# A change to a kernel

A Trainium2 kernel in Tile for eight cores. Each change is traced through the code before it is run; then its result is given, and at the end why.

## The inputs

From the reference program:

~~~python
kernel_name = 'mk_prb_d2_jaxref_r8_d37282'
~~~

The reference program's inputs, by name, type and shape, before any split over the cores:

~~~text
L0_attn_x: bfloat16 [2, 512, 256]
L0_attn_wq_idx: bfloat16 [256, 2048]
L0_attn_wk_idx: bfloat16 [256, 128]
L0_attn_w_iw: bfloat16 [256, 16]
L0_attn_wq: bfloat16 [256, 2048]
L0_attn_wk: bfloat16 [256, 128]
L0_attn_wv: bfloat16 [256, 128]
L0_attn_wo: bfloat16 [2048, 256]
L0_ffn_w_router: bfloat16 [256, 8]
L0_ffn_w_gate: bfloat16 [8, 256, 512]
L0_ffn_w_up: bfloat16 [8, 256, 512]
L0_ffn_w_down: bfloat16 [8, 512, 256]
L1_attn_A_log: bfloat16 [256, 16]
L1_attn_D_skip: bfloat16 [256]
L1_attn_W_x: bfloat16 [256, 96]
L1_attn_W_dt: bfloat16 [64, 256]
L1_attn_b_dt: bfloat16 [256]
L1_ffn_w_gate: bfloat16 [256, 1024]
L1_ffn_w_up: bfloat16 [256, 1024]
L1_ffn_w_down: bfloat16 [1024, 256]
~~~

## The kernel

This version passes the check below.

~~~python
import numpy as np
import ml_dtypes
import concourse.bass as bass
import concourse.tile as tile
from concourse import mybir
F32 = mybir.dt.float32
BF = mybir.dt.bfloat16
H16 = mybir.dt.float16
ALU = mybir.AluOpType
ACTF = mybir.ActivationFunctionType
GRP = [list(range(8))]
NEG = -1.0e30
CAP = 56
def input_shard_spec():
    return {
        "L0_attn_x": ("core_a", None, None),
        "L1_attn_A_log": (("core_b", "hbm"), None),
        "L1_attn_W_dt": (None, ("core_b", "hbm")),
        "L1_attn_b_dt": (("core_b", "hbm"),),
    }
def _tables():
    p = np.arange(128)
    eye = np.eye(128, dtype=np.float32)
    cbf = np.concatenate([eye, NEG * eye], 1).astype(ml_dtypes.bfloat16)
    sumsel = (p[:, None] // 16 == np.arange(8)[None]).astype(np.float32)
    fold = (p[:, None] % 32 == np.arange(32)[None]).astype(np.float32)
    c16 = np.concatenate([eye, sumsel, fold], 1).astype(np.float16)
    grp = (p[:, None] // 32 == np.arange(4)[None]).astype(np.float32)
    eye = np.concatenate([eye, np.tile(fold, (1, 4)), grp], 1)
    j, r, i = np.meshgrid(np.arange(4), np.arange(4), np.arange(32), indexing="ij")
    key = (128 * j + 4 * i + r).reshape(-1)
    mask = np.stack([(key[None] > (4 * p + rr)[:, None]) for rr in range(4)]).astype(ml_dtypes.bfloat16)
    par = np.stack([np.broadcast_to(np.arange(2) == r % 2, (128, 2)) for r in range(4)]).astype(ml_dtypes.bfloat16)
    mask = np.concatenate([mask, par], 2)
    before = (p[:, None] < p[None]).astype(np.float32)
    slots = np.broadcast_to(np.arange(1, CAP + 1, dtype=np.float32), (128, CAP))
    disp = np.concatenate([before, slots], 1).astype(np.float16)
    ids = np.zeros((4, 128, 2, 2, 128), np.float16)
    for dg in range(4):
        for c in range(64):
            d = 64 * dg + c
            for th in range(2):
                ids[dg, d % 128, th, d // 128, 64 * th + c] = 1.0
    return cbf, c16, eye, mask, ids.reshape(4, 128, 512), disp
def kernel(tc, ins, outs):
    nc = tc.nc
    out = outs[0]
    v, s, g, t_, sy = nc.vector, nc.scalar, nc.gpsimd, nc.tensor, nc.sync
    cbf_d, c16_d, eye_d, mask_d, ids_d, disp_d = [nc.inline_tensor(a, name=f"tab{i}") for i, a in enumerate(_tables())]
    from contextlib import ExitStack, nullcontext
    with ExitStack() as st:
        W = st.enter_context(tc.sbuf_pool(name="w", bufs=1))
        A = st.enter_context(tc.sbuf_pool(name="a", bufs=1))
        R = st.enter_context(tc.sbuf_pool(name="rot", bufs=4))
        PS = st.enter_context(tc.psum_pool(name="ps", bufs=3))
        PM = st.enter_context(tc.psum_pool(name="pm", bufs=3))
        PA = st.enter_context(tc.psum_pool(name="pa", bufs=1))
        E = mybir.EngineType
        st.enter_context(tc.manual_schedule(engines={E.PE, E.Activation, E.DVE, E.SP}))
        chain = [None]
        nc_engines = mybir.ALL_ENGINES
        def pool(f):
            if chain[0] is None:
                chain[0] = f().ins
            else:
                with tc.issue_after(chain[0]):
                    r = f()
                chain[0] = r.ins
            return chain[0]
        def share(dst, src, stream, **pat):
            with tc.issue_after(chain[0]) if chain[0] is not None else nullcontext():
                with tc.collective(replica_groups=GRP, shared_outs=[dst], sems=1, stream=stream) as cc:
                    (sem,) = cc.sems
                    inc = cc.remote_dma_broadcast_einops(dst, src, remote_sem=sem, **pat)
                    chain[0] = [i for i in nc.cur_bb.bb.instructions[-40:] if isinstance(i, mybir.InstRemoteDMABroadcastHostgenTriggerAnt)][-1]
                    cc.wait_inc(sem, inc, acquire=[dst])
        def ps(name, shape=(128, 512), dt=F32):
            return PS.tile(list(shape), dt, name=name, tag="mm")
        def pm(name, shape=(128, 512), dt=F32):
            return PM.tile(list(shape), dt, name=name, tag="mo")
        def mm(o, l, r, start, stop, **k):
            return t_.matmul(o, lhsT=l, rhs=r, start=start, stop=stop, **k)
        def kpn(nm):
            return ins[nm][:, :].rearrange("(k p) n -> p k n", p=128)
        xball = W.tile([128, 4, 256], BF, name="xball")
        xsrc = ins["L0_attn_x"][0].rearrange("(p r) d -> p r d", r=4)
        sy.dma_start(out=xball[:, 0:2], in_=xsrc[:, 0:2])
        s.dma_start(out=xball[:, 2:4], in_=xsrc[:, 2:4])
        s.preload_act_table_set("natural_log_exp_and_others")
        r_v = v.snap(v.partition_id() % 4)
        eye32 = W.tile([128, 260], F32, name="eye32")
        s.dma_start(out=eye32[:], in_=eye_d[:, :])
        c16 = W.tile([128, 168], H16, name="c16")
        sy.dma_start(out=c16[:], in_=c16_d[:, :])
        wsm = W.tile([128, 2, 24], BF, name="wsm")
        s.dma_start(out=wsm[:, :, 0:16], in_=kpn("L0_attn_w_iw"))
        s.dma_start(out=wsm[:, :, 16:24], in_=kpn("L0_ffn_w_router"))
        wqi = W.tile([128, 2, 2048], BF, name="wqi")
        wkk = W.tile([128, 2, 384], BF, name="wkk")
        for q in range(4):
            sy.dma_start(out=wqi[:, :, q * 512:(q + 1) * 512], in_=kpn("L0_attn_wq_idx")[:, :, q * 512:(q + 1) * 512])
            if q == 1:
                sy.dma_start(out=wkk[:, :, 0:128], in_=kpn("L0_attn_wk_idx"))
        cbf = W.tile([128, 256], BF, name="cbf")
        sy.dma_start(out=cbf[:], in_=cbf_d[:, :])
        p_s = sy.snap(sy.partition_id())
        r_s = p_s % 4
        disp = W.tile([128, 128 + CAP], H16, name="disp")
        sy.dma_start(out=disp[:], in_=disp_d[:, :])
        c01p = W.tile([128, 514], BF, name="c01")
        c01 = c01p[:, 0:512]
        sy.dma_start(out=c01p[:], in_=mask_d[bass.ds(r_s, 1), :, :].squeeze(0))
        for q, nm in ((1, "L0_attn_wk"), (2, "L0_attn_wv")):
            sy.dma_start(out=wkk[:, :, q * 128:(q + 1) * 128], in_=kpn(nm))
        ident16 = c16[:, 0:128]
        identbf = cbf[:, 0:128]
        negid = cbf[:, 128:256]
        wxr = W.tile([128, 2, 2, 8, 16], BF, name="wxr")
        wxT = W.tile([64, 2, 128], BF, name="wxT")
        eps = W.tile([128, 1], F32, name="eps")
        zt = W.tile([128, 512], H16, name="zt")
        v.memset(zt[:], 0.0)
        v.memset(eps[:], 1e-5)
        ones = W.tile([128, 1], F32, name="ones")
        v.memset(ones[:], 1.0)
        def warm(n):
            o = ps("warm")
            for _ in range(n):
                mm(o[:], zt[:, 0:128], zt[:], True, True)
        warm(8)
        b4_t = t_.snap((t_.partition_id() // 4) * 4)
        pT = A.tile([128, 4, 4, 16, 32], BF, name="pT")
        vaug = A.tile([128, 4, 129], BF, name="vaug")
        wz = W.tile([128, 2, 2, 128], H16, name="wz")
        dmat = A.tile([128, 2, 256], H16, name="dmat")
        diag = A.tile([128, 4, 640], H16, name="diag")
        v.memset(diag[:], 0.0)
        def stats(src, mv):
            st6 = R.tile([128, 6], F32, name="st6", tag="st6")
            v.bn_stats(out=st6[:], in_=src)
            v.bn_aggr(out=mv, in_=st6[:])
        def rstd(var, n, nm):
            rs = R.tile([128, n], F32, name=nm + "r", tag=f"rs{n}")
            ve = R.tile([128, n], F32, name=nm + "e", tag=f"ve{n}")
            s.activation(ve[:], var, ACTF.Ln, bias=eps[:])
            s.activation(rs[:], ve[:], ACTF.Exp, scale=-0.5)
            return rs
        def norm(dst, src, mean, rs):
            v.tensor_scalar(out=dst, in0=src, scalar1=mean, scalar2=rs, op0=ALU.subtract, op1=ALU.mult)
        xo = A.tile([128, 256], BF, name="xo")
        xown = xball[:, bass.ds(r_v, 1), :].squeeze(1)
        mv1 = A.tile([128, 2], F32, name="mv1")
        stats(xown, mv1[:])
        rs1 = rstd(mv1[:, 1:2], 1, "ln1")
        mvb = A.tile([128, 4, 2], F32, name="mvb")
        rsb = []
        xn32 = A.tile([128, 256], F32, name="xn32")
        for q in range(2):
            for r in (2 * q, 2 * q + 1):
                stats(xball[:, r, :], mvb[:, r, :])
            if q == 0:
                rsb.append(rstd(mvb[:, 0:2, 1], 2, "lnb0"))
                norm(xn32[:], xown, mv1[:, 0:1], rs1[:])
        w32 = W.tile([128, 2, 24], F32, name="w32")
        v.tensor_copy(w32[:], wsm[:])
        tp = ps("tp", (128, 2, 128))
        for k in range(2):
            t_.transpose(tp[:, k, :], xn32[:, k * 128:(k + 1) * 128], eye32[:, 0:128])
        xnT = A.tile([128, 2, 128], H16, name="xnT")
        s.copy(out=xnT[:], in_=tp[:])
        xnT32 = A.tile([128, 2, 128], F32, name="xnT32")
        s.copy(out=xnT32[:], in_=tp[:])
        rsb.append(rstd(mvb[:, 2:4, 1], 2, "lnb1"))
        xnb = A.tile([128, 4, 256], H16, name="xnb")
        for r in range(4):
            norm(xnb[:, r, :], xball[:, r, :], mvb[:, r, 0:1], rsb[r // 2][:, r % 2:r % 2 + 1])
        def proj_mm(wt, q, nm, pool=None):
            o = (pool or ps)(nm)
            for hh in range(4):
                h = 4 * q + hh
                for k in range(2):
                    mm(o[:, hh * 128:(hh + 1) * 128], wt[:, k, h * 128:(h + 1) * 128], xnT[:, k, :], k == 0, k == 1)
            return o
        def evac(eng, dst, src):
            if eng == "s":
                s.copy(out=dst, in_=src)
            else:
                v.tensor_copy(dst, src)
        qiT = A.tile([128, 2048], H16, name="qiT")
        kiT = A.tile([128, 512], H16, name="kiT")
        def qi(q, eng):
            o = proj_mm(wqi, q, "qi", pm if q > 0 else ps)
            evac(
                eng,
                qiT[:, q * 512:(q + 1) * 512].rearrange("p (g h t) -> p g h t", g=4, h=4),
                o[:].rearrange("p (h g t) -> p g h t", h=4, g=4),
            )
        qi(0, "s")
        qi(1, "s")
        lg = PA.tile([128, 24], F32, name="lg", tag="pa0")
        for k in range(2):
            mm(lg[:], xnT32[:, k, :], w32[:, k, :], k == 0, k == 1)
        iw = A.tile([128, 24], F32, name="iw")
        v.tensor_copy(iw[:], lg[:])
        rw = A.tile([128, 16, 4], F32, name="rw")
        v.tensor_tensor(
            out=rw[:],
            in0=iw[:, 0:16].unsqueeze(2).broadcast_to([128, 16, 4]),
            in1=eye32[:, 256:260].unsqueeze(1).broadcast_to([128, 16, 4]),
            op=ALU.mult,
        )
        rt = iw[:, 16:24]
        mx = A.tile([128, 8], F32, name="mx")
        v.max(out=mx[:], in_=rt)
        ex = A.tile([128, 8], F32, name="ex")
        nmx = A.tile([128, 1], F32, name="nmx")
        xb = A.tile([128, 2, 512], H16, name="xb")
        for k in range(2):
            tq = ps("tq", (128, 4, 128), H16)
            for r in range(4):
                t_.transpose(tq[:, r, :], xnb[:, r, k * 128:(k + 1) * 128], ident16)
            dst = xb[:, k, :].rearrange("p (j r i) -> p r j i", j=4, r=4)
            src = tq[:].rearrange("p r (j i) -> p r j i", j=4)
            if k == 0:
                s.copy(out=dst, in_=src)
            else:
                v.tensor_copy(dst, src)
        v.tensor_scalar(out=nmx[:], in0=mx[:, 0:1], scalar1=-1.0, scalar2=None, op0=ALU.mult)
        o2 = proj_mm(wqi, 2, "qi", pm)
        evac("s", qiT[:, 1024:1536].rearrange("p (g h t) -> p g h t", g=4, h=4), o2[:].rearrange("p (h g t) -> p g h t", h=4, g=4))
        pw = PA.tile([128, 4, 4, 4], F32, name="pw", tag="pa1")
        mm(pw[:].rearrange("p q h g -> p (q h g)"), eye32[:, 128:256], rw[:].rearrange("p h g -> p (h g)"), True, True)
        pwm = A.tile([128, 4, 4, 4], F32, name="pwm")
        v.tensor_tensor(
            out=pwm[:].rearrange("p q h g -> p q g h"),
            in0=pw[:].rearrange("p q h g -> p q g h"),
            in1=eye32[:, 256:260].unsqueeze(1).unsqueeze(1).broadcast_to([128, 4, 4, 4]),
            op=ALU.mult,
        )
        iwp = A.tile([128, 4, 4], F32, name="iwp")
        v.tensor_reduce(out=iwp[:], in_=pwm[:].rearrange("p q h g -> p q g h"), axis=mybir.AxisListType.X, op=ALU.add)
        o = ps("ki")
        for k in range(2):
            mm(o[:], wkk[:, k, 0:128], xb[:, k, :], k == 0, k == 1)
        s.copy(out=kiT[:], in_=o[:])
        sel = A.tile([128, 8], H16, name="sel")
        v.tensor_scalar(out=sel[:], in0=rt, scalar1=mx[:, 1:2], scalar2=None, op0=ALU.is_ge)
        o3 = proj_mm(wqi, 3, "qi", pm)
        rk = PA.tile([128, 8], F32, name="rk", tag="pa1")
        mm(rk[:], disp[:, 0:128], sel[:], True, True)
        rkm = A.tile([128, 8], H16, name="rkm")
        v.scalar_tensor_tensor(out=rkm[:], in0=rk[:], scalar=1.0, in1=sel[:], op0=ALU.add, op1=ALU.mult)
        P = A.tile([128, 8, CAP], H16, name="P")
        v.tensor_tensor(
            out=P[:],
            in0=disp[:, 128:128 + CAP].unsqueeze(1).broadcast_to([128, 8, CAP]),
            in1=rkm[:].unsqueeze(2).broadcast_to([128, 8, CAP]),
            op=ALU.is_equal,
        )
        evac("s", qiT[:, 1536:2048].rearrange("p (g h t) -> p g h t", g=4, h=4), o3[:].rearrange("p (h g t) -> p g h t", h=4, g=4))
        exd = W.tile([128, 16, 8, 16], H16, name="exd")
        pool(lambda: g.tensor_copy(exd[:], ident16.rearrange("p (i d) -> p i d", d=8).unsqueeze(3).broadcast_to([128, 16, 8, 16])))
        wq = W.tile([128, 2, 2048], BF, name="wq")
        for q in range(4):
            sy.dma_start(out=wq[:, :, q * 512:(q + 1) * 512], in_=kpn("L0_attn_wq")[:, :, q * 512:(q + 1) * 512])
        wge = W.tile([128, 2, 512], BF, name="wge")
        sy.dma_start(out=wge[:], in_=ins["L0_ffn_w_gate"][bass.ds(p_s, 1), :, :].squeeze(0).rearrange("(k p) n -> p k n", p=128))
        wue = W.tile([128, 2, 512], BF, name="wue")
        sy.dma_start(out=wue[:], in_=ins["L0_ffn_w_up"][bass.ds(p_s, 1), :, :].squeeze(0).rearrange("(k p) n -> p k n", p=128))
        wde = W.tile([128, 4, 256], BF, name="wde")
        wo = W.tile([128, 16, 256], BF, name="wo")
        for q in range(4):
            pool(lambda: g.tensor_tensor(
                out=diag[:, q].rearrange("p (g c) -> p g c", g=4)[:, :, 0:32],
                in0=c16[:, 136:168].unsqueeze(1).broadcast_to([128, 4, 32]),
                in1=iwp[:, q].unsqueeze(2).broadcast_to([128, 4, 32]),
                op=ALU.mult,
            ))
        pool(lambda: g.memset(vaug[:, :, 128:129], 1.0))
        pool(lambda: g.memset(wz[:], 0.0))
        s.activation(ex[:], rt, ACTF.Exp, bias=nmx[:])
        xn16 = A.tile([128, 256], H16, name="xn16")
        pool(lambda: g.tensor_copy(xn16[:], xn32[:]))
        xdT = A.tile([128, 8, 2, CAP], H16, name="xdT")
        xall = A.tile([128, 8, 2 * CAP], H16, name="xall")
        def dispatch(k):
            o = pm("xd", (128, 8 * CAP))
            mm(o[:], xn16[:, k * 128:(k + 1) * 128], P[:].rearrange("p e s -> p (e s)"), True, True)
            s.copy(out=xdT[:, :, k, :], in_=o[:].rearrange("p (e s) -> p e s", e=8))
        kT = A.tile([128, 512], H16, name="kT")
        qT = A.tile([128, 2048], H16, name="qT")
        hT = A.tile([128, 4, 8 * CAP], BF, name="hT")
        v.tensor_copy(xo[:], xown)
        def qp(q, eng, pool=None):
            o = proj_mm(wq, q, "q", pool)
            evac(eng, qT[:, q * 512:(q + 1) * 512], o[:])
        ips = PA.tile([128, 512], F32, name="ips", tag="pa0")
        rls = {}
        banks = []
        for q in (0, 2):
            banks += [[(q, 3)], [(q, 0), (q, 2)], [(q, 1), (q + 1, 1)], [(q + 1, 0), (q + 1, 2)], [(q + 1, 3)]]
        def L(b):
            o = ps("L")
            off = 0
            for q, gt in banks[b]:
                n = 128 * gt + 128
                lq = qiT[:, (4 * q + gt) * 128:(4 * q + gt + 1) * 128]
                if b == 9:
                    o_ = pm("L2")
                    mm(o_[:, 256:512], lq, kiT[:, 256:512], True, True)
                    n = 256
                mm(o[:, off:off + n], lq, kiT[:, 0:n], True, True)
                off += n
            rl = R.tile([128, 512], H16, name="rl", tag="rl")
            if b == 9:
                rl2 = R.tile([128, 512], H16, name="rl2", tag="us")
                s.activation(rl[:, 0:256], o[:, 0:256], ACTF.Relu)
                v.tensor_scalar(out=rl2[:, 256:512], in0=o_[:, 256:512], scalar1=0.0, scalar2=None, op0=ALU.max)
                rls[10] = rl2
            elif b % 2 == 0:
                s.activation(rl[:], o[:], ACTF.Relu)
            else:
                v.tensor_scalar(out=rl[:], in0=o[:], scalar1=0.0, scalar2=None, op0=ALU.max)
            rls[b] = rl
        L(0)
        L(1)
        L(2)
        ov = pm("v")
        for j in range(4):
            for k in range(2):
                mm(ov[:, j * 128:(j + 1) * 128], xb[:, k, j * 128:(j + 1) * 128], wkk[:, k, 256:384], k == 0, k == 1)
        v.tensor_copy(vaug[:, :, 0:128], ov[:].rearrange("p (j d) -> p j d", j=4))
        mm(ips[:], negid, c01, True, False)
        for b in range(10):
            off = 0
            for q, gt in banks[b]:
                n = 128 * gt + 128
                for lo, hi in ((256, 512), (0, 256)) if b == 9 else ((0, n),):
                    mm(ips[:, lo:hi], diag[:, q, 128 * gt:128 * gt + 128], rls[10 if lo else b][:, off + lo:off + hi], False, b == 9 and lo == 0)
                off += n
            if b + 3 < 10:
                L(b + 3)
            if b == 1:
                comb = A.tile([128, 8], F32, name="comb")
                csum = A.tile([128, 1], F32, name="csum")
                crec = A.tile([128, 1], F32, name="crec")
                v.scalar_tensor_tensor(out=comb[:], in0=rt, scalar=mx[:, 1:2], in1=ex[:], op0=ALU.is_ge, op1=ALU.mult)
                v.tensor_reduce(out=csum[:], in_=comb[:], axis=mybir.AxisListType.X, op=ALU.add)
                v.reciprocal(out=crec[:], in_=csum[:])
                v.tensor_scalar(out=comb[:], in0=comb[:], scalar1=crec[:], scalar2=None, op0=ALU.mult)
                cw = A.tile([128, 2, 8], F32, name="cw")
                v.tensor_tensor(
                    out=cw[:],
                    in0=comb[:].unsqueeze(1).broadcast_to([128, 2, 8]),
                    in1=c01p[:, 512:514].unsqueeze(2).broadcast_to([128, 2, 8]),
                    op=ALU.mult,
                )
                dispatch(0)
            if b == 2:
                dispatch(1)
                share(xall[:], xdT[:].rearrange("p e k s -> p e (k s)"), "g1", rearrange="R p S f -> S p R f")
                Pc = A.tile([128, 8, 2, CAP], BF, name="Pc")
                for h in range(2):
                    pool(lambda: g.tensor_tensor(out=Pc[:, :, h, :], in0=P[:], in1=cw[:, h, :].unsqueeze(2).broadcast_to([128, 8, CAP]), op=ALU.mult))
                s.copy(out=wde[0:1, 0, 0:1], in_=xdT[0:1, 0, 1, 0:1])
                sy.dma_start(out=wde[:], in_=ins["L0_ffn_w_down"][bass.ds(p_s, 1), :, :].squeeze(0).rearrange("(k p) n -> p k n", p=128))
                for q in range(2):
                    sy.dma_start(out=wo[:, 8 * q:8 * q + 8, :], in_=ins["L0_attn_wo"][1024 * q:1024 * q + 1024, :].rearrange("(h p) n -> p h n", p=128))
                wx = W.tile([128, 2, 96], BF, name="wx")
                sy.dma_start(out=wx[:], in_=kpn("L1_attn_W_x"))
                wdt = W.tile([64, 64], BF, name="wdt")
                sy.dma_start(out=wdt[:], in_=ins["L1_attn_W_dt"][:, :])
                bdt = W.tile([128, 1], BF, name="bdt")
                for q in range(2):
                    sy.dma_start(out=bdt[q * 64:(q + 1) * 64, :], in_=ins["L1_attn_b_dt"][:].unsqueeze(1))
                alog = W.tile([128, 8], BF, name="alog")
                dsk = W.tile([128, 2], BF, name="dsk")
                with nc.allow_non_contiguous_dma(reason="tiny tables"):
                    sy.dma_start(out=alog[:], in_=ins["L1_attn_A_log"][:, :].rearrange("(i d) n -> (d n) i", i=8))
                    sy.dma_start(out=dsk[:], in_=ins["L1_attn_D_skip"][:].rearrange("(k p) -> p k", p=128))
                wg2 = W.tile([128, 2, 1024], BF, name="wg2")
                sy.dma_start(out=wg2[:], in_=kpn("L1_ffn_w_gate"))
                wu2 = W.tile([128, 2, 1024], BF, name="wu2")
                sy.dma_start(out=wu2[:], in_=kpn("L1_ffn_w_up"))
                ids = W.tile([128, 2, 2, 128], H16, name="ids")
                sy.dma_start(out=ids[:], in_=ids_d[bass.ds(r_s, 1), :, :].squeeze(0).rearrange("p (h k n) -> p h k n", h=2, k=2))
                wd2 = W.tile([128, 2, 4, 256], BF, name="wd2")
                sy.dma_start(out=wd2[:], in_=ins["L1_ffn_w_down"][:, :].rearrange("(h p j) n -> p h j n", p=128, j=4))
        m8 = A.tile([128, 4, 8], F32, name="m8")
        wk0 = A.tile([128, 512], F32, name="wk0")
        wk1 = A.tile([128, 512], F32, name="wk1")
        cur = ips
        for q in range(4):
            v.max(out=m8[:, q, :], in_=cur[:])
            if q < 3:
                nxt = wk0 if q % 2 == 0 else wk1
                v.match_replace(out=nxt[:], in_to_replace=m8[:, q, :], in_values=cur[:], imm_value=-3.0e38)
                cur = nxt
        m01 = A.tile([128, 512], BF, name="m01")
        v.scalar_tensor_tensor(out=m01[:], in0=ips[:], scalar=m8[:, 3, 7:8], in1=c01, op0=ALU.is_ge, op1=ALU.is_gt)
        s.preload_act_table_set("silu_and_others")
        def unit(ht, direct):
            og = pm("eg", (128, 8 * CAP))
            ou = pm("eu", (128, 8 * CAP))
            for o, wt in ((og, wge), (ou, wue)):
                for k in range(2):
                    mm(
                        o[:].rearrange("p (r s) -> p r s", r=8),
                        wt[:, k, ht * 128:(ht + 1) * 128],
                        xall[:, :, k * CAP:(k + 1) * CAP],
                        k == 0,
                        k == 1,
                    )
            sg = R.tile([128, 8 * CAP], BF, name="sg", tag="hh")
            s.activation(sg[:], og[:], ACTF.Silu)
            dst = hT[:, ht, :]
            if direct is None:
                return lambda: v.tensor_tensor(out=dst, in0=ou[:], in1=sg[:], op=ALU.mult)
            if direct:
                v.tensor_tensor(out=dst, in0=ou[:], in1=sg[:], op=ALU.mult)
            else:
                us = R.tile([128, 8 * CAP], BF, name="eus", tag="us")
                s.copy(out=us[:], in_=ou[:])
                pool(lambda: g.tensor_tensor(out=dst, in0=us[:], in1=sg[:], op=ALU.mult))
        scale = float(128 ** -0.5)
        qv = qT[:].rearrange("p (h t) -> p h t", h=16)
        ys = A.tile([2 * CAP, 8, 256], BF, name="ys")
        def S(j, h0, nh):
            n = 128 - 32 * j
            o = ps("S")
            ov = o[:, 0:nh * n].rearrange("p (h t) -> p h t", h=nh)
            mm(ov, kT[:, j * 128:(j + 1) * 128], qv[:, h0:h0 + nh, 32 * j:128], True, True)
            s.activation(pT[:, j, j:4, h0:h0 + nh, :], ov.rearrange("p h (g t) -> p g h t", t=32), ACTF.Exp, scale=scale)
        def keep(j, h0, nh, eng):
            pv = pT[:, j, j:4, h0:h0 + nh, :]
            mv = mT[:, j, 32 * j:128].rearrange("p (g t) -> p g t", t=32)
            eng.tensor_tensor(out=pv, in0=pv, in1=mv.unsqueeze(2).broadcast_to([128, 4 - j, nh, 32]), op=ALU.mult)
        ysv = ys[:].rearrange("p (q h) f -> p q h f", h=2)
        eys = {}
        def down_mm(q, lo, hi):
            if lo == 0:
                eys[q] = pm("ey", (2 * CAP, 2, 256))
            for x in range(lo, hi):
                hh, ht = divmod(x, 4)
                pr = 2 * q + hh
                mm(eys[q][:, hh, :], hT[:, ht, pr * 2 * CAP:(pr + 1) * 2 * CAP], wde[:, ht, :], ht == 0, ht == 3)
        def down_out(q):
            o = eys[q]
            s.copy(out=ysv[:, 2 * q:2 * q + 2, 0, :], in_=o[:])
            pool(lambda: g.tensor_copy(ysv[:, 2 * q:2 * q + 2, 1, :], ysv[:, 2 * q:2 * q + 2, 0, :]))
        PcT = A.tile([2 * CAP, 8, 128], BF, name="PcT")
        def combine():
            o = ps("pt", (2 * CAP, 8, 128), BF)
            for e in range(8):
                t_.transpose(o[:, e, :], Pc[:, e].rearrange("p h s -> p (h s)"), identbf)
            s.copy(out=PcT[:], in_=o[:])
        on = A.tile([128, 16, 128], BF, name="on")
        rden = A.tile([128, 16], F32, name="rden")
        oT = A.tile([128, 16, 128], BF, name="oT")
        x1p = PA.tile([128, 256], F32, name="x1p", tag="pa0")
        def PV(h0, nh, act=False):
            o = pm("o", (128, 3, 129))
            for hh in range(nh):
                q, gt = divmod(h0 + hh, 4)
                for j in range(gt + 1):
                    mm(o[:, hh, :], pT[:, j, gt, 4 * q:4 * q + 4, :].rearrange("p h t -> p (h t)"), vaug[:, j, :], j == 0, j == gt)
            v.reciprocal(out=rden[:, h0:h0 + nh], in_=o[:, 0:nh, 128])
            if act:
                for hh in range(nh):
                    s.mul(on[:, h0 + hh, :], o[:, hh, 0:128], rden[:, h0 + hh:h0 + hh + 1])
            else:
                v.tensor_tensor(out=on[:, h0:h0 + nh, :], in0=o[:, 0:nh, 0:128], in1=rden[:, h0:h0 + nh].unsqueeze(2).broadcast_to([128, nh, 128]), op=ALU.mult)
        def T(q):
            o = pm("oT", (128, 4, 128), BF)
            for hh in range(4):
                t_.transpose(o[:, hh, :], on[:, 4 * q + hh, :], identbf)
            dst = oT[:, 4 * q:4 * q + 4, :].rearrange("p h (g t) -> p g h t", g=4)
            src = o[:].rearrange("p g (h t) -> p g h t", h=4)
            if q < 3:
                s.copy(out=dst, in_=src)
            else:
                s.copy(out=dst[:, :, 0:2], in_=src[:, :, 0:2])
                v.tensor_copy(dst[:, :, 2:4], src[:, :, 2:4])
        def WO(q):
            for hh in range(4):
                mm(x1p[:], oT[:, 4 * q + hh, :], wo[:, 4 * q + hh, :], False, q + hh == 6)
        o = ps("k")
        for k in range(2):
            mm(o[:], wkk[:, k, 128:256], xb[:, k, :], k == 0, k == 1)
        s.copy(out=kT[:], in_=o[:])
        unit(0, False)
        unit(1, False)
        qp(0, "s")
        unit(2, False)
        qp(1, "s")
        u3 = unit(3, None)
        qp(2, "v", pm)
        s.preload_act_table_set("natural_log_exp_and_others")
        S(0, 0, 4)
        S(0, 4, 4)
        mt = ps("mt", (128, 4, 128), BF)
        for j in range(4):
            t_.transpose(mt[:, j, :], m01[:, j * 128:(j + 1) * 128], identbf)
        mT = A.tile([128, 4, 128], BF, name="mT")
        v.tensor_copy(mT[:], mt[:])
        u3()
        qp(3, "v", pm)
        for k in range(2):
            pool(lambda: g.tensor_copy(wxr[:, k], wx[:, k, 64:96].rearrange("p (q n) -> p q n", q=2).unsqueeze(2).broadcast_to([128, 2, 8, 16])))
        pool(lambda: g.memset(dmat[:], 0.0))
        S(1, 0, 4)
        down_mm(0, 0, 3)
        S(1, 4, 4)
        down_mm(0, 3, 4)
        keep(0, 0, 8, v)
        S(2, 0, 8)
        down_mm(0, 4, 6)
        keep(1, 0, 8, v)
        S(3, 0, 8)
        down_mm(0, 6, 8)
        S(0, 8, 4)
        keep(2, 0, 8, v)
        keep(3, 0, 8, v)
        S(0, 12, 4)
        mm(x1p[:], identbf, xo[:], True, False)
        PV(0, 3)
        S(1, 8, 4)
        S(1, 12, 4)
        keep(0, 8, 8, v)
        down_out(0)
        PV(3, 3)
        S(2, 8, 8)
        keep(1, 8, 8, v)
        S(3, 8, 8)
        down_mm(1, 0, 8)
        down_out(1)
        yr = A.tile([2 * CAP, 8, 256], BF, name="yr")
        share(yr[:], ys[:], "g2", rearrange="R p S f -> S p R f")
        combine()
        keep(2, 8, 8, v)
        keep(3, 8, 8, v)
        PV(6, 2)
        negA = A.tile([128, 8], F32, name="negA")
        s.activation(negA[:], alog[:], ACTF.Exp)
        T(0)
        PV(8, 3)
        T(1)
        PV(11, 3)
        WO(0)
        WO(1)
        PV(14, 2)
        T(2)
        okt = A.tile([128, 24], F32, name="okt")
        v.tensor_scalar(out=okt[:, 0:16], in0=rden[:], scalar1=1.0e-30, scalar2=None, op0=ALU.is_ge)
        v.tensor_scalar(out=okt[:, 16:24], in0=rkm[:], scalar1=float(CAP), scalar2=None, op0=ALU.is_le)
        okc = A.tile([128, 1], F32, name="okc")
        v.scalar_tensor_tensor(out=okt[:, 0:16], in0=rden[:], scalar=1.0e30, in1=okt[:, 0:16], op0=ALU.is_le, op1=ALU.mult)
        v.tensor_reduce(out=okc[:], in_=okt[:], axis=mybir.AxisListType.X, op=ALU.min)
        for e in range(8):
            mm(x1p[:], PcT[:, e, :], yr[:, e, :], False, False)
        T(3)
        okp = PA.tile([1, 1], F32, name="okp", tag="pa1")
        mm(okp[:], okc[:], ones[:], True, True)
        oki = A.tile([1, 1], mybir.dt.int32, name="oki")
        v.tensor_copy(oki[:], okp[:])
        WO(2)
        WO(3)
        okr = nc.values_load(oki[:], engines=nc_engines, min_val=0, max_val=128)
        big = A.tile([128, 512], F32, name="big")
        with tc.If(okr != 128):
            v.tensor_scalar(out=big[:], in0=m01[:], scalar1=1.0, scalar2=1.0e30, op0=ALU.subtract, op1=ALU.mult)
            with tc.For_i(0, 16, 1) as h:
                o = ps("fS")
                mm(o[:], qT[:, bass.ds(h * 128, 128)], kT[:], True, True)
                sm = R.tile([128, 512], F32, name="fsm", tag="dA")
                v.tensor_tensor(out=sm[:], in0=o[:], in1=big[:], op=ALU.add)
                m1 = R.tile([128, 2], F32, name="fm", tag="mvf")
                v.tensor_reduce(out=m1[:, 0:1], in_=sm[:], axis=mybir.AxisListType.X, op=ALU.max)
                v.tensor_scalar(out=m1[:, 0:1], in0=m1[:, 0:1], scalar1=-scale, scalar2=None, op0=ALU.mult)
                fp = R.tile([128, 512], BF, name="fp", tag="us")
                s.activation(fp[:], sm[:], ACTF.Exp, bias=m1[:, 0:1], scale=scale, accum_out=m1[:, 1:2])
                v.reciprocal(out=m1[:, 1:2], in_=m1[:, 1:2])
                v.tensor_scalar(out=fp[:], in0=fp[:], scalar1=m1[:, 1:2], scalar2=None, op0=ALU.mult)
                o = ps("fT", (128, 4, 128), BF)
                for j in range(4):
                    t_.transpose(o[:, j, :], fp[:, j * 128:(j + 1) * 128], identbf)
                ft = R.tile([128, 4, 128], BF, name="ft", tag="hh")
                s.copy(out=ft[:], in_=o[:])
                o = ps("fo", (128, 128))
                for j in range(4):
                    mm(o[:], vaug[:, j, 0:128], ft[:, j, :], j == 0, j == 3)
                s.copy(out=oT[:, bass.ds(h, 1), :].squeeze(1), in_=o[:])
            acc = A.tile([128, 256], F32, name="acc")
            accb = A.tile([128, 256], BF, name="accb")
            v.memset(acc[:], 0.0)
            with tc.For_i(0, 8, 1) as e:
                for wt, nm in ((wge, "gate"), (wue, "up"), (wde, "down")):
                    sy.dma_start(out=wt[:], in_=ins["L0_ffn_w_" + nm][bass.ds(e, 1), :, :].squeeze(0).rearrange("(k p) n -> p k n", p=128))
                fo_ = []
                for wt in (wge, wue):
                    o = ps("fe", (128, 4, 128))
                    for ht in range(4):
                        for k in range(2):
                            mm(o[:, ht, :], wt[:, k, ht * 128:(ht + 1) * 128], xnT[:, k, :], k == 0, k == 1)
                    fo_.append(o)
                fs = R.tile([128, 4, 128], F32, name="fs", tag="dA")
                s.activation(fs[:], fo_[0][:], ACTF.Exp, scale=-1.0)
                v.tensor_scalar(out=fs[:], in0=fs[:], scalar1=1.0, scalar2=None, op0=ALU.add)
                v.reciprocal(out=fs[:], in_=fs[:])
                v.tensor_tensor(out=fs[:], in0=fo_[0][:], in1=fs[:], op=ALU.mult)
                fh = R.tile([128, 4, 128], BF, name="fh", tag="us")
                v.tensor_tensor(out=fh[:], in0=fo_[1][:], in1=fs[:], op=ALU.mult)
                o = ps("fy", (128, 256))
                for ht in range(4):
                    mm(o[:], fh[:, ht, :], wde[:, ht, :], ht == 0, ht == 3)
                ce = R.tile([128, 1], F32, name="ce", tag="ce")
                v.tensor_copy(ce[:], comb[:, bass.ds(e, 1)])
                v.scalar_tensor_tensor(out=acc[:], in0=o[:], scalar=ce[:], in1=acc[:], op0=ALU.mult, op1=ALU.add)
            v.tensor_copy(accb[:], acc[:])
            mm(x1p[:], identbf, xo[:], True, False)
            mm(x1p[:], identbf, accb[:], False, False)
            for h in range(16):
                mm(x1p[:], oT[:, h, :], wo[:, h, :], False, h == 15)
        chain[0] = None
        x1 = A.tile([128, 256], F32, name="x1")
        mv2 = A.tile([128, 2], F32, name="mv2")
        o1 = ps("wxt", (64, 2, 128), BF)
        for k in range(2):
            t_.transpose(o1[:, k, :], wx[:, k, 0:64], identbf)
        warm(5)
        stats(x1p[:], mv2[:])
        rs2 = rstd(mv2[:, 1:2], 1, "ln2")
        v.tensor_copy(wxT[:], o1[:])
        s.preload_act_table_set("silu_and_others")
        xn2 = A.tile([128, 256], H16, name="xn2")
        norm(xn2[:], x1p[:], mv2[:, 0:1], rs2[:])
        tp = ps("tp2", (128, 2, 128), H16)
        for k in range(2):
            t_.transpose(tp[:, k, :], xn2[:, k * 128:(k + 1) * 128], ident16)
        xn2T = A.tile([128, 2, 128], H16, name="xn2T")
        v.tensor_copy(xn2T[:], tp[:])
        o = ps("wz", (128, 2, 64))
        for k in range(2):
            mm(o[:, k, :], wxT[:, k, :], wdt[:], True, True)
        for th in range(2):
            v.tensor_copy(wz[:, th, :, 64 * th:64 * th + 64], o[:])
        xall2 = A.tile([128, 8, 256], H16, name="xall2")
        share(xall2[:], xn2T[:].rearrange("p k t -> p (k t)"), "g3", repeat="R p f -> S p R f")
        bdt32 = A.tile([128, 1], F32, name="bdt32")
        dskf = A.tile([128, 2], F32, name="dskf")
        v.tensor_scalar(out=negA[:], in0=negA[:], scalar1=-1.0, scalar2=None, op0=ALU.mult)
        v.tensor_copy(bdt32[:], bdt[:])
        v.tensor_copy(dskf[:], dsk[:])
        for k in range(2):
            v.tensor_scalar(out=dmat[:, k, k * 128:(k + 1) * 128], in0=ident16, scalar1=dskf[:, k:k + 1], scalar2=None, op0=ALU.mult)
        wg2v = wg2[:].rearrange("p k (h q j) -> p k h j q", h=2, j=4)
        wu2v = wu2[:].rearrange("p k (h q j) -> p k h j q", h=2, j=4)
        hf = A.tile([128, 2, 4, 128], H16, name="hf")
        ha = A.tile([128, 2, 4, 128], H16, name="ha")
        sgs, ogs = [], []
        def ffn_mm(o, wt, gh):
            for j in range(4):
                for k in range(2):
                    mm(o[:, j, :], wt[:, k, gh, j, :], xn2T[:, k, :], k == 0, k == 1)
        ous = []
        for gh in range(2):
            og = pm("fg", (128, 4, 128))
            ffn_mm(og, wg2v, gh)
            sg = R.tile([128, 4, 128], F32, name="sg2", tag="dA")
            s.activation(sg[:], og[:], ACTF.Silu)
            sgs.append(sg)
        for gh in range(2):
            ou = (ps if gh == 0 else pm)("fu", (128, 4, 128))
            ffn_mm(ou, wu2v, gh)
            ous.append(ou)
        s.preload_act_table_set("natural_log_exp_and_others")
        M = A.tile([128, 2, 2, 128], H16, name="M")
        N = A.tile([128, 2, 2, 128], H16, name="N")
        def absval(gh):
            v.tensor_scalar(out=ha[:, gh].bitcast(mybir.dt.uint16), in0=hf[:, gh].bitcast(mybir.dt.uint16), scalar1=0x7FFF, scalar2=None, op0=ALU.bitwise_and)
        def gate(gh, mag=True):
            if mag:
                absval(gh)
            v.tensor_tensor(out=M[:, gh], in0=ha[:, gh, 0:2, :], in1=ha[:, gh, 2:4, :], op=ALU.max)
            v.tensor_tensor(out=N[:, gh], in0=ha[:, gh, 0:2, :], in1=ha[:, gh, 2:4, :], op=ALU.min)
        v.tensor_tensor(out=hf[:, 0], in0=ous[0][:], in1=sgs[0][:], op=ALU.mult)
        gate(0)
        hs = A.tile([128, 2, 4, 128], BF, name="hs")
        def xt(k, th=None):
            lo, hi = (0, 128) if th is None else (64 * th, 64 * th + 64)
            return xall2[:, bass.ds(b4_t, 4), k * 128 + lo:k * 128 + hi].rearrange("p r t -> p t r")
        zp = ps("zp", (128, 256))
        for th in range(2):
            for k in range(2):
                mm(zp[:].rearrange("p (t r) -> p t r", r=4), wz[:, th, k, :], xt(k, th), th + k == 0, th + k == 2)
        az = A.tile([128, 256], F32, name="az")
        s.activation(az[:], zp[:], ACTF.Abs, bias=bdt32[:])
        s.activation(az[:], az[:], ACTF.Exp, scale=-1.0)
        s.activation(az[:], az[:], ACTF.Ln, bias=1.0)
        xs = ps("xs", (128, 256))
        for th in range(2):
            for k in range(2):
                mm(xs[:].rearrange("p (t r) -> p t r", r=4), ids[:, th, k, :], xt(k, th), th + k == 0, th + k == 2)
        bc = A.tile([128, 2, 512], BF, name="bc")
        bo = []
        xs16 = A.tile([128, 256], H16, name="xs16")
        v.tensor_copy(xs16[:], xs[:])
        z = A.tile([128, 256], F32, name="z")
        v.tensor_scalar(out=z[:], in0=zp[:], scalar1=bdt32[:], scalar2=0.0, op0=ALU.add, op1=ALU.max)
        for q in range(2):
            o = pm("bcr")
            for k in range(2):
                mm(o[:].rearrange("p (t r) -> p t r", r=4), wxr[:, k, q].rearrange("p d n -> p (d n)"), xt(k), k == 0, k == 1)
            bo.append(o)
        s.copy(out=bc[:, 0, :], in_=bo[0][:])
        dt16 = A.tile([128, 256], H16, name="dt16")
        v.tensor_tensor(out=dt16[:], in0=z[:], in1=az[:], op=ALU.add)
        xr = ps("xr")
        for th in range(2):
            mm(xr[:, th * 256:(th + 1) * 256], exd[:, 8 * th].rearrange("p d n -> p (d n)"), xs16[:], True, True)
        xB = A.tile([128, 512], F32, name="xB")
        v.tensor_tensor(out=xB[:], in0=xr[:], in1=bc[:, 0, :], op=ALU.mult)
        u16 = A.tile([128, 256], H16, name="u16")
        pool(lambda: g.tensor_tensor(out=u16[:], in0=xs16[:], in1=dt16[:], op=ALU.mult))
        yp = PA.tile([128, 256], F32, name="yp", tag="pa0")
        def yps(a):
            return yp[:, 192 * a:192 + 64 * a].rearrange("p (r d) -> p r d", r=4)
        fin = A.tile([128, 2, 4, 256], BF, name="fin")
        fo = A.tile([128, 256], BF, name="fo")
        fall = A.tile([128, 8, 256], BF, name="fall")
        yos = [A.tile([128, 192 - 128 * a], BF, name=f"yo{a}") for a in range(2)]
        yalls = [A.tile([128, 8, 192 - 128 * a], BF, name=f"yall{a}") for a in range(2)]
        tiles = {}
        def rep(i):
            dr = ps("dr")
            for th in range(2):
                mm(dr[:, th * 256:(th + 1) * 256], exd[:, 8 * th + i].rearrange("p d n -> p (d n)"), dt16[:], True, True)
            if i > 0:
                ur = pm("ur")
            for th in range(2 if i > 0 else 0):
                mm(ur[:, th * 256:(th + 1) * 256], exd[:, 8 * th + i].rearrange("p d n -> p (d n)"), u16[:], True, True)
            dA = R.tile([128, 512], F32, name="dA", tag="dA")
            if i == 0:
                s.activation(dA[:], dr[:], ACTF.Exp, scale=negA[:, i:i + 1])
            dB = R.tile([128, 512], BF, name="dB", tag="dB")
            if i == 0:
                dr2 = pm("dr2")
                for th in range(2):
                    mm(dr2[:, th * 256:(th + 1) * 256], exd[:, 8 * th].rearrange("p d n -> p (d n)"), dt16[:], True, True)
                v.tensor_tensor(out=dB[:], in0=dr2[:], in1=xB[:], op=ALU.mult)
            else:
                if i == 1:
                    v.tensor_tensor(out=dB[:], in0=ur[:], in1=bc[:, 0, :], op=ALU.mult)
                else:
                    us = R.tile([128, 512], BF, name="us", tag="us")
                    s.copy(out=us[:], in_=ur[:])
                    pool(lambda: g.tensor_tensor(out=dB[:], in0=us[:], in1=bc[:, 0, :], op=ALU.mult))
                s.activation(dA[:], dr[:], ACTF.Exp, scale=negA[:, i:i + 1])
            tiles[i] = (dA, dB)
        def scan(i):
            dA, dB = tiles[i]
            hh = R.tile([128, 512], BF, name="hh", tag="hh")
            v.tensor_tensor_scan(out=hh[:], data0=dA[:], data1=dB[:], initial=0.0, op0=ALU.mult, op1=ALU.add)
            return hh
        def ysum(i, hh):
            hc = R.tile([128, 512], BF, name="hc", tag="hc")
            v.tensor_tensor(out=hc[:], in0=hh[:], in1=bc[:, 1, :], op=ALU.mult)
            hv = hc[:].rearrange("p (t r) -> p r t", r=4)
            for r in range(4):
                mm(yps(i // 6)[:, r, 8 * (i % 6):8 * (i % 6) + 8], hv[:, r, :], c16[:, 128:136], i + r == 0, True, skip_group_check=True)
        def send(a):
            s.copy(out=yos[a][:], in_=yp[:, 192 * a:192 + 64 * a])
            share(yalls[a][:], yos[a][:], f"g5{a}", repeat="R p f -> S p R f")
        def final(a):
            lo, hi = 48 * a, 48 + 16 * a
            for b in range(2):
                v.tensor_tensor(
                    out=fin[:, b].rearrange("p r (g d) -> p r g d", g=4)[:, :, :, lo:hi],
                    in0=fall[:, 4 * b:4 * b + 4, :].rearrange("p r (g d) -> p r g d", g=4)[:, :, :, lo:hi],
                    in1=yalls[a][:, 4 * b:4 * b + 4, :].rearrange("p g (r d) -> p r g d", r=4),
                    op=ALU.add,
                )
                if a == 1:
                    (sy if b == 0 else s).dma_start(out=out[b].rearrange("(p r) d -> p r d", r=4), in_=fin[:, b])
        fps = PA.tile([128, 256], F32, name="fps", tag="pa1")
        def ffn1b():
            for k in range(2):
                mm(fps[:], xn2T[:, k, :], dmat[:, k, :], k == 0, False)
            for gh in range(2):
                for j in range(4):
                    mm(fps[:], hs[:, gh, j, :], wd2[:, gh, j, :], False, gh == 1 and j == 3)
        def ffn2():
            v.tensor_tensor(out=fo[:], in0=fps[:], in1=x1[:], op=ALU.add)
            share(fall[:], fo[:], "g4", repeat="R p f -> S p R f")
        def sparse(gh):
            v.tensor_tensor(out=ha[:, gh], in0=ha[:, gh], in1=M[:, gh, 0, :].unsqueeze(1).broadcast_to([128, 4, 128]), op=ALU.is_ge)
            pool(lambda: g.tensor_tensor(out=hs[:, gh], in0=hf[:, gh], in1=ha[:, gh], op=ALU.mult))
        rep(0)
        s.copy(out=bc[:, 1, :], in_=bo[1][:])
        oc = wk0[:].rearrange("p (j t) -> p j t", j=4)
        s.copy(out=oc, in_=ous[1][:])
        pool(lambda: g.tensor_tensor(out=hf[:, 1], in0=oc, in1=sgs[1][:], op=ALU.mult))
        s.copy(out=x1[:], in_=x1p[:])
        hh = [scan(0)]
        rep(1)
        hh.append(scan(1))
        rep(2)
        s.activation(ha[:, 1], hf[:, 1], ACTF.Abs)
        rep(3)
        gate(1, False)
        v.tensor_tensor(out=M[:, :, 0, :], in0=M[:, :, 0, :], in1=M[:, :, 1, :], op=ALU.min)
        v.tensor_tensor(out=N[:, :, 0, :], in0=N[:, :, 0, :], in1=N[:, :, 1, :], op=ALU.max)
        v.tensor_tensor(out=M[:, :, 0, :], in0=M[:, :, 0, :], in1=N[:, :, 0, :], op=ALU.max)
        sparse(0)
        sparse(1)
        for i in range(1, 8):
            if i > 1:
                hh.append(scan(i))
            if i + 3 < 8:
                rep(i + 3)
            if i == 3:
                ffn1b()
            if i < 6:
                ysum(i - 1, hh[i - 1])
            if i == 5:
                ysum(i, hh[i])
                ffn2()
                send(0)
        ysum(6, hh[6])
        ysum(7, hh[7])
        send(1)
        final(0)
        final(1)
~~~

## The check

Each version is built for the chip and then run in the instruction-level simulator with its race detector on. The run must end, and the outputs must be finite and agree with the reference within bounds. A version can fail by a data race, a semaphore race, a deadlock, NaN or inf, wrong values, a read of memory that it has not written, or a refusal by the build. The simulator fills memory that was never written with NaN and refuses most reads of bytes that still belong to an earlier tile. Tile gives a tile its slot at its first write; tiles of one tag take their slots in the order in which the code first writes them, while other ready work may be reordered; a deadlock over slots is found when the kernel is built. The race detector takes semaphore waits and drains, with what follows from them, as order. Queue order serves between TensorE's matmuls and transposes, except in the row-tile case below; on another engine it does not order a compute instruction's write after an earlier compute instruction's read, whatever the distance. It also counts as data races, when nothing orders them, two engines on one PSUM bank and 32-partition quadrant, reads included; two matmuls from different row tiles of one tiling mode into one bank and quadrant; and two Pool instructions in which different Q7 cores both read or both write the same 16 partitions, the cores being counted from each operand's start partition. A wait on an engine's compute instruction covers its earlier compute instructions. Most reads of SBUF or PSUM bytes last written under another tensor's name are refused, padding included.

## Change 1, to the kernel above

~~~diff
--- before.py
+++ after.py
@@ -565,6 +565,31 @@
         v.tensor_copy(oki[:], okp[:])
         WO(2)
         WO(3)
+        x1 = A.tile([128, 256], F32, name="x1")
+        mv2 = A.tile([128, 2], F32, name="mv2")
+        xn2 = A.tile([128, 256], H16, name="xn2")
+        xn2T = A.tile([128, 2, 128], H16, name="xn2T")
+        def ln2(between=None):
+            stats(x1p[:], mv2[:])
+            s.copy(out=x1[:], in_=x1p[:])
+            rs2 = rstd(mv2[:, 1:2], 1, "ln2")
+            if between:
+                between()
+            norm(xn2[:], x1[:], mv2[:, 0:1], rs2[:])
+            tp = ps("tp2", (128, 2, 128), H16)
+            for k in range(2):
+                t_.transpose(tp[:, k, :], xn2[:, k * 128:(k + 1) * 128], ident16)
+            v.tensor_copy(xn2T[:], tp[:])
+        o1 = ps("wxt", (64, 2, 128), BF)
+        for k in range(2):
+            t_.transpose(o1[:, k, :], wx[:, k, 0:64], identbf)
+        warm(4)
+        owz = PA.tile([128, 2, 64], F32, name="wz_ps", tag="pa1")
+        def prep_wz():
+            v.tensor_copy(wxT[:], o1[:])
+            for k in range(2):
+                mm(owz[:, k, :], wxT[:, k, :], wdt[:], True, True)
+        ln2(prep_wz)
         okr = nc.values_load(oki[:], engines=nc_engines, min_val=0, max_val=128)
         big = A.tile([128, 512], F32, name="big")
         with tc.If(okr != 128):
@@ -621,31 +646,13 @@
             mm(x1p[:], identbf, accb[:], False, False)
             for h in range(16):
                 mm(x1p[:], oT[:, h, :], wo[:, h, :], False, h == 15)
+            ln2()
         chain[0] = None
-        x1 = A.tile([128, 256], F32, name="x1")
-        mv2 = A.tile([128, 2], F32, name="mv2")
-        o1 = ps("wxt", (64, 2, 128), BF)
-        for k in range(2):
-            t_.transpose(o1[:, k, :], wx[:, k, 0:64], identbf)
-        warm(5)
-        stats(x1p[:], mv2[:])
-        rs2 = rstd(mv2[:, 1:2], 1, "ln2")
-        v.tensor_copy(wxT[:], o1[:])
         s.preload_act_table_set("silu_and_others")
-        xn2 = A.tile([128, 256], H16, name="xn2")
-        norm(xn2[:], x1p[:], mv2[:, 0:1], rs2[:])
-        tp = ps("tp2", (128, 2, 128), H16)
-        for k in range(2):
-            t_.transpose(tp[:, k, :], xn2[:, k * 128:(k + 1) * 128], ident16)
-        xn2T = A.tile([128, 2, 128], H16, name="xn2T")
-        v.tensor_copy(xn2T[:], tp[:])
-        o = ps("wz", (128, 2, 64))
-        for k in range(2):
-            mm(o[:, k, :], wxT[:, k, :], wdt[:], True, True)
-        for th in range(2):
-            v.tensor_copy(wz[:, th, :, 64 * th:64 * th + 64], o[:])
         xall2 = A.tile([128, 8, 256], H16, name="xall2")
         share(xall2[:], xn2T[:].rearrange("p k t -> p (k t)"), "g3", repeat="R p f -> S p R f")
+        for th in range(2):
+            v.tensor_copy(wz[:, th, :, 64 * th:64 * th + 64], owz[:])
         bdt32 = A.tile([128, 1], F32, name="bdt32")
         dskf = A.tile([128, 2], F32, name="dskf")
         v.tensor_scalar(out=negA[:], in0=negA[:], scalar1=-1.0, scalar2=None, op0=ALU.mult)
@@ -669,10 +676,9 @@
             sg = R.tile([128, 4, 128], F32, name="sg2", tag="dA")
             s.activation(sg[:], og[:], ACTF.Silu)
             sgs.append(sg)
-        for gh in range(2):
-            ou = (ps if gh == 0 else pm)("fu", (128, 4, 128))
-            ffn_mm(ou, wu2v, gh)
-            ous.append(ou)
+        ou = ps("fu", (128, 4, 128))
+        ffn_mm(ou, wu2v, 0)
+        ous.append(ou)
         s.preload_act_table_set("natural_log_exp_and_others")
         M = A.tile([128, 2, 2, 128], H16, name="M")
         N = A.tile([128, 2, 2, 128], H16, name="N")
@@ -718,6 +724,9 @@
         xr = ps("xr")
         for th in range(2):
             mm(xr[:, th * 256:(th + 1) * 256], exd[:, 8 * th].rearrange("p d n -> p (d n)"), xs16[:], True, True)
+        ou = pm("fu", (128, 4, 128))
+        ffn_mm(ou, wu2v, 1)
+        ous.append(ou)
         xB = A.tile([128, 512], F32, name="xB")
         v.tensor_tensor(out=xB[:], in0=xr[:], in1=bc[:, 0, :], op=ALU.mult)
         u16 = A.tile([128, 256], H16, name="u16")
@@ -800,7 +809,6 @@
         oc = wk0[:].rearrange("p (j t) -> p j t", j=4)
         s.copy(out=oc, in_=ous[1][:])
         pool(lambda: g.tensor_tensor(out=hf[:, 1], in0=oc, in1=sgs[1][:], op=ALU.mult))
-        s.copy(out=x1[:], in_=x1p[:])
         hh = [scan(0)]
         rep(1)
         hh.append(scan(1))
~~~

### Trace

1. Hunks in order.
   - Hunk 1 (before `values_load`): `x1`, `mv2`, `xn2`, `xn2T` are created earlier. A function `ln2` does statistics, a copy of `x1p`, rstd, norm, transposes and evacuation. `o1` (tag `mm`), `warm(4)` and `owz` (tag `pa1`) are added, then `ln2(prep_wz)` runs.
   - Hunk 2 (end of the `If`, then after it): a second `ln2()` closes the fallback. The old block after the `If` goes. The two copies into `wz` now follow `share(..., "g3")` and read `owz`.
   - Hunk 3: only the first `fu` (tag `mm`) stays in the early place.
   - Hunk 4: the second `fu` (tag `mo`) is written after `xr`.
   - Hunk 5: the late `s.copy(out=x1[:], in_=x1p[:])` goes.

2. Tag `pa1`, one slot. First writes in order are `pw`, `rk`, `okp`, `owz`, `fps`. `okp` has one reader, `v.tensor_copy(oki[:], okp[:])`, which precedes `ln2` on VectorE. `owz` is first written in `prep_wz`, after `v.tensor_copy(wxT[:], o1[:])`.
   Can `owz` wait for something behind it? TensorE waits for the copies of `okp` and `o1`; both need only earlier TensorE work. `fps` needs the two `wz` copies, and those stand before `ffn1b` in VectorE order. No cycle arises in the `pa1` slot.

3. Shape of `owz`: `wxT[:, k, :]` is [64,128] and `wdt` is [64,64], so each product is [128,64], at columns 0–63 and 64–127 of one bank. The second `start=True` clears bits, not data, by the Trainium skill's PSUM page. Neither half accumulates, so the first half survives. Both products use input rows 0–63, hence one row tile. All 128 columns are written before the read, which goes to `wz[:, th, :, 64 * th:64 * th + 64]`, shape [128,2,64], as needed.

4. Tag `mm` around `ln2`, three slots. The live set is `wxt`, `warm`, `tp2`. `wxt` is read by the copy to `wxT`; `warm` has no reader and ends with its fourth matmul; `tp2` is read by the copy to `xn2T`. All three readers precede `values_load`, so the loops in the `If` find the slots freed. The second `ln2` takes one `tp2`, after `fy` was read. It uses no `mo` or `pa` tile that is new.

5. `x1p` is read by two engines: `stats(x1p[:], mv2[:])` on VectorE and `s.copy(out=x1[:], in_=x1p[:])` on ScalarE. Do two reads of one bank meet? The bank and quadrants are the same, which the PSUM page counts as a collision even for reads. Tile keeps dependencies by bank, and serializes a same-bank pair of two engines within one tensor. So the copy waits for `bn_stats`. `T(3)` already relies on that rule, with `s.copy` and `v.tensor_copy` on disjoint parts of one `o`. The norm then reads `x1` from SBUF, which leaves no third access.

6. The read of `x1p` precedes the `If`. Is the sum complete there? `WO(3)` issues the matmul with `q + hh == 6`, that is stop, and stands before `ln2`. The combine matmuls with `PcT` precede it also. If the branch is taken, `mm(x1p[:], identbf, xo[:], True, False)` overwrites the bank. That is a write after reads on two other engines, both of the same tile, so semaphores are generated. The second `ln2` follows `h == 15` and rewrites `mv2`, `x1`, `xn2` and `xn2T`, each with tracked accesses. Nothing between the two calls uses these four.

7. Names before reads. `xn2T` is written on the unconditional path, so its readers after the `If` (`share`, `ffn_mm`, `ffn1b`) find it written whether or not the branch is taken. `x1` in `ffn2` is likewise written. `wx` and `wdt` were loaded by the DMAs in the `b == 2` step. `wz` is zeroed by Pool long before, and the copies of `owz` precede `zp`, its reader. The removed late `x1` copy only held `x1p` longer; `yp` in tag `pa0` now waits for earlier readers.

8. ScalarE tables: before the branch the set is `natural_log_exp_and_others`; `ln2` uses Ln and Exp. The fallback uses Exp and copies, then Ln again. The preload of silu follows the `If`. No value changes.

9. The moved `fu`, tag `mo`, three slots. Old order: `fg`, `fg`, `fu`, `bcr`, `bcr`, `dr2`. New order: `fg`, `fg`, `bcr`, `bcr`, `fu`, `dr2`. Both `fg` are freed by the Silu activations.
   At `fu`, at most the two `bcr` are live, so a third slot is there. At `dr2` in `rep(0)`, `bcr1` and `fu` are still live, since `s.copy(out=bc[:, 1, :], ...)` and `s.copy(out=oc, ...)` follow `rep(0)`. Does `dr2` find a slot? `bcr0` was read by `s.copy(out=bc[:, 0, :], in_=bo[0][:])`, earlier on ScalarE, so one slot is free. It is also the oldest, so strict rotation would choose it too.
   `rep(1)` then writes `ur` after both remaining copies in ScalarE order. `rep(0)`'s activation on ScalarE needs only `dr`, so it cannot block those copies.

10. TensorE order around it: `xr` waits for `xs16`, then `fu` waits only for a slot and `xn2T`, then `dr` waits for `dt16`. VectorE's `xB` and `dt16` need nothing from `fu`. `ous[1]` is first used at `oc`, after the append; `ous[0]` keeps its place. In tag `mm` the order stays `fu`, `zp`, `xs`, `xr`, `dr`, and `hf[:, 0]` reads `fu` before `zp` is written.

11. Values: `x1` is the same fp32 sum, and norm takes the same mean and rstd. Space is unchanged in SBUF; PSUM stays at 3 + 3 + 2 banks. Could the early `ln2` meet inf? Only where a `rden` check fails in a degenerate input; with ordinary inputs `x1p` is finite.

12. Weighing: no fault was followed to a failure. The riskiest access is the pair of reads of `x1p` by VectorE and ScalarE, closed by same-bank serialization within the tensor. Next is `dr2`'s slot, closed by the copy of `bo[0]`. The forecast is a pass; what remains open is how the builder treats tiles rewritten inside the `If`.

Verdict before the run: it passes the check (chance of passing: 86 in 100).

### Result

The version passed the check.

## Why change 1 passed

A near version deadlocked:

~~~text
concourse.bass_interp.DeadlockException: Deadlock detected!
Tile fS_829 (needed by I-815, BassTileConditionalBlock from kernel.py::595) is waiting for a slot of tag 'mm' of pool 'ps' (bufs=3); only 1 of that tag's slots is held (by wz_783), but this control-flow block can't start until as many are free as its body uses.
If the tiles on a line above must be live at the same time, raise bufs= for their tag or give some of them another tag.
Core 0, ins I-936, InstLoadActFuncSet from kernel.py::651 deadlocked waiting for instruction I-815, BassTileConditionalBlock from kernel.py::595 to start in instruction I-936
[cut]
~~~

From that version to this one:

~~~diff
--- before.py
+++ after.py
@@ -585,5 +585,5 @@
             t_.transpose(o1[:, k, :], wx[:, k, 0:64], identbf)
         warm(4)
-        owz = ps("wz", (128, 2, 64))
+        owz = PA.tile([128, 2, 64], F32, name="wz_ps", tag="pa1")
         def prep_wz():
             v.tensor_copy(wxT[:], o1[:])
~~~

`owz` is written before the `If` by `prep_wz`, but its only readers, the two copies into `wz[:, th, :, 64 * th:64 * th + 64]`, stand after the `If`, so its slot is held across the whole block.

The near version took `owz` from `ps("wz", (128, 2, 64))`, tag `mm`, three slots. Its message says the block's `fS` cannot get a slot with only `wz_783` held, because the block cannot start until as many slots are free as its body uses. Two were free, so the body needs three; `fS`, `fT`, `fo`, `fe`, `fe`, `fy` and `tp2` all draw on that tag. The copies that would free `wz_783` follow the block in the VectorE order that `tc.manual_schedule` fixes, so the build found a deadlock; I-936 also waits for block I-815.

The line that holds is `owz = PA.tile([128, 2, 64], F32, name="wz_ps", tag="pa1")`. The body writes no `pa1` tile: its own PSUM tiles are in `mm`, and `x1p` is the existing `pa0` tile. The earlier `pa1` holder, `okp`, is read by `v.tensor_copy(oki[:], okp[:])` before `owz` is written, and `fps` comes after the `wz` copies. The `mm` tiles `wxt`, `warm` and `tp2` finish before the block.

The deciding rule comes from the message. The original kernel wrote and read its `wz` tile after the `If`.

On a chip. No chip run of this version is shown, and a pass in the simulator leaves that open.

The trace in hindsight. The forecast was right. Steps 2 and 4 decided it: `owz` sits in `pa1`, and the `mm` tiles have finished before the block. Neither asks what `owz` holds while the block waits, and step 12 ranks other places first.

Step 4, "All three readers", is false by its own words: `warm` has no reader, so there are two. Step 9, "needs only `dr`", is false: the activation also reads `negA`. Step 9, "writes `ur` after both remaining copies", holds in code order only: `ur` is a TensorE write that needs one free `mo` slot, so nothing makes it wait for both. Step 10, "waits only for a slot and `xn2T`", is false: `ffn_mm` also reads `wu2`. Step 10, "reads `fu` before `zp` is written", holds in code order only; `fu`, `zp` and `xs` can fill the three `mm` slots, so nothing makes `zp` wait.

The pass settles, for the checker, the doubt about tiles rewritten inside the `If` as far as the build goes.

To carry over. When a change moves a PSUM tile's write before a Tile `If` while its readers stay after it, check that the tile's tag still has as many slots free as the block's body uses for its own tiles, counting all of these as needed free before it starts.
